# A change to a kernel

A Trainium2 kernel in Tile. Each change is traced through the code before it is run; then its result is given, and at the end why.

## The inputs

From the reference program:

~~~python
kernel_name = 'mk_conv_attn_hybrid_d2_conv_nchw128_12d5b2'
~~~

The reference program's inputs, by name, type and shape:

~~~text
x: float32 [4, 128, 64, 64]
L0_conv_ln_w: float32 [128]
L0_conv_ln_b: float32 [128]
L0_conv_lc_fc1_w: float32 [128, 1, 3, 3]
L0_conv_lc_fc1_b: float32 [128]
L0_conv_lc_ln_w: float32 [128]
L0_conv_lc_ln_b: float32 [128]
L0_conv_lc_fc2_w: float32 [128, 128]
L0_conv_lc_fc2_b: float32 [128]
L0_conv_in_proj_w: float32 [128, 32]
L0_conv_conv1d_w: float32 [64, 4]
L0_conv_conv1d_b: float32 [64]
L0_conv_x_proj_w: float32 [34, 64]
L0_conv_dt_proj_w: float32 [64, 2]
L0_conv_dt_proj_b: float32 [64]
L0_conv_A_log: float32 [64, 16]
L0_conv_D_skip: float32 [64]
L0_conv_out_proj_w: float32 [32, 64]
L0_conv_proj_w: float32 [128, 128]
L0_conv_proj_b: float32 [128]
L0_conv_skip_scale: float32 [1]
L1_attn_W_qkv: float32 [128, 384]
L1_attn_b_qkv: float32 [384]
L1_attn_W_proj: float32 [128, 128]
L1_attn_b_proj: float32 [128]
L1_ffn_router_w: float32 [128, 8]
L1_ffn_router_b: float32 [8]
L1_ffn_expert_w: float32 [8, 128, 128]
L1_ffn_expert_b: float32 [8, 128]
~~~

## The kernel

This version passes the check below. Parts that the changes do not touch are left out, as marked.

~~~python
from collections import deque
from contextlib import ExitStack
import concourse.bass as bass
import concourse.tile as tile
from concourse import mybir
from concourse.masks import make_identity
from concourse._compat import with_exitstack
F32 = mybir.dt.float32
F32R = mybir.dt.float32r
I32 = mybir.dt.int32
AF = mybir.ActivationFunctionType
ALU = mybir.AluOpType
AX = mybir.AxisListType
PSUM = bass.MemoryType.PSUM
P = 128
C = 128
EPS = 1e-5
BLK = 512
NT = BLK // P
IMG = 64
DI = 64
NST = 16
DH = 32
NH = 4
NE = 8
ATT_SCALE = 1.0 / (128.0**0.5)
SCORE_MAX = 50.0
VALUE_MAX = 1e12
@with_exitstack
def conv_mamba_attn_moe_kernel(ctx: ExitStack, tc: tile.TileContext, t: dict):
    nc = tc.nc
    x, out = t["x"], t["out"]
    B, _, L = x.shape
    NB = L // BLK
    NTILE = L // P
    ROWS = BLK // IMG
    const = ctx.enter_context(tc.tile_pool(name="const", bufs=1))
    small = ctx.enter_context(tc.tile_pool(name="small", bufs=4))
    dram = ctx.enter_context(tc.tile_pool(name="dram", bufs=2, space=bass.MemoryType.DRAM))
    tsave = dram.tile([B, P, NTILE * C], F32, name="tsave", bufs=1)
    setup = ExitStack()
    scratch = setup.enter_context(tc.tile_pool(name="scratch", bufs=1))
    def load(name, shape=None, src=None, eng=nc.sync, pool=const):
        src = t[name] if src is None else src
        w = pool.tile(list(shape or src.shape), F32, name=f"w_{name}")
        eng.dma_start(out=w, in_=src)
        return w
    ident = const.tile([P, P], F32, name="ident")
    make_identity(nc, ident)
    ones = const.tile([1, P], F32, name="ones")
    nc.gpsimd.memset(ones, 1.0)
    mhalf = const.tile([P, NT], F32, name="mhalf")
    nc.gpsimd.memset(mhalf, -0.5)
    rev = const.tile([P, NE], F32, name="rev")
# ... lines 55 to 69 left out
    taps = const.tile([P, 9, P], F32, name="taps")
    for k in range(9):
        nc.vector.tensor_scalar_mul(taps[:, k, :], ident, fc1w[:, k : k + 1])
    inxc = const.tile([P, 2, P], F32, name="inxc")
# ... lines 74 to 76 left out
    amat = const.tile([P, NST], F32, name="amat")
    nc.scalar.activation(amat, alog, AF.Exp)
    nc.vector.tensor_scalar_mul(amat, amat, -1.0)
    wdt = const.tile([P, P], F32, name="wdt")
    crow = const.tile([P, C], F32, name="crow")
    general = const.tile([1, 1], I32, name="general")
    with (
        tc.tile_pool(name="bound", bufs=1) as bd,
        tc.tile_pool(name="ps_w", bufs=2, space=PSUM) as ps_w,
    ):
        pw = ps_w.tile([P, P], F32, name="pw")
        nc.tensor.matmul(pw, lhsT=xdt, rhs=dtT, start=True, stop=True)
        nc.vector.tensor_copy(wdt, pw)
        pw = ps_w.tile([P, P], F32, name="pw")
        nc.tensor.matmul(pw[0:1, :], lhsT=bvc, rhs=wp, start=True, stop=True)
        crow1 = bd.tile([1, C], F32, name="crow1")
        nc.vector.tensor_add(crow1, pw[0:1, :], bp)
        pw = ps_w.tile([P, P], F32, name="pw")
        nc.tensor.matmul(pw, lhsT=ones, rhs=crow1, start=True, stop=True)
        nc.vector.tensor_copy(crow, pw)
        sq = bd.tile([P, 2 * NH + 1], F32, name="sq")
        nc.vector.memset(sq, 0.0)
        bsq = bd.tile([DH, 2 * NH], F32, name="bsq")
        for i, (w, bias) in enumerate(((wqn, bqn), (wkn, bkn))):
            for h in range(NH):
                r = slice(DH * h, DH * h + DH)
                pw = ps_w.tile([P, P], F32, name="pw")
                nc.tensor.matmul(pw[0:DH, 0:DH], lhsT=w[:, r], rhs=w[:, r], start=True, stop=True)
                g = bd.tile([DH, DH], F32, name="g", bufs=2)
                nc.vector.tensor_copy(g, pw[0:DH, 0:DH])
                pw = ps_w.tile([P, P], F32, name="pw")
# ... lines 108 to 110 left out
                k = NH * i + h
                nc.vector.tensor_reduce(sq[0:DH, k : k + 1], g, AX.X, ALU.add)
                nc.vector.tensor_copy(bsq[:, k : k + 1], bias[r, :])
        nc.vector.tensor_mul(bsq, bsq, bsq)
        g = bd.tile([P, C], F32, name="gv")
        nc.vector.tensor_mul(g, wv, wv)
        nc.vector.tensor_reduce(sq[:, 2 * NH : 2 * NH + 1], g, AX.X, ALU.add)
        col1 = bd.tile([P, 1], F32, name="col1")
        nc.vector.memset(col1, 1.0)
        pw = ps_w.tile([P, P], F32, name="pw")
        nc.tensor.matmul(pw[0:1, 0 : 2 * NH + 1], lhsT=col1, rhs=sq, start=True, stop=True)
        norm = bd.tile([1, 2 * NH + 1], F32, name="norm")
        nc.vector.tensor_copy(norm, pw[0:1, 0 : 2 * NH + 1])
        pw = ps_w.tile([P, P], F32, name="pw")
        nc.tensor.matmul(pw[0:1, 0 : 2 * NH], lhsT=col1[0:DH, :], rhs=bsq, start=True, stop=True)
        bnorm = bd.tile([1, 2 * NH], F32, name="bnorm")
        nc.vector.tensor_copy(bnorm, pw[0:1, 0 : 2 * NH])
        power = bd.tile([1, 4 * NH], F32, name="power")
        nc.gpsimd.memset(power[:, 0 : 2 * NH], 0.125)
        nc.gpsimd.memset(power[:, 2 * NH :], 0.5)
        wn = bd.tile([1, 2 * NH], F32, name="wn")
        nc.gpsimd.tensor_tensor(wn, norm[:, 0 : 2 * NH], power[:, 0 : 2 * NH], ALU.pow)
        nc.gpsimd.tensor_tensor(bnorm, bnorm, power[:, 2 * NH :], ALU.pow)
        most = bd.tile([1, 2 * NH], F32, name="most")
        nc.vector.scalar_tensor_tensor(most, wn, 1.001 * float(C) ** 0.5, bnorm, ALU.mult, ALU.add)
        score = bd.tile([1, NH], F32, name="score")
        nc.vector.tensor_mul(score, most[:, 0:NH], most[:, NH:])
        fine = bd.tile([1, NH + 1], F32, name="fine")
# ... lines 139 to 142 left out
        ok = bd.tile([1, 1], F32, name="ok")
        nc.vector.tensor_reduce(ok, fine, AX.X, ALU.min)
        nc.vector.tensor_scalar(ok, ok, -1.0, 1.0, ALU.mult, ALU.add)
        nc.vector.tensor_copy(general, ok)
    setup.close()
    def any_scores(whole, tok):
        wq, wk, bq, bk, bv, bp = (load(k, pool=whole) for k in ("wq", "wk", "bq", "bk", "bv", "bp"))
        def normalised(src, psum):
            st = small.tile([P, NT, 6], F32, name="st")
            mv = small.tile([P, NT, 2], F32, name="mv")
            for j in range(NT):
                nc.vector.bn_stats(out=st[:, j, :], in_=src[:, j, :])
            for j in range(NT):
                nc.vector.bn_aggr(out=mv[:, j, :], in_=st[:, j, :])
            rs = small.tile([P, NT], F32, name="rs")
            nc.gpsimd.tensor_scalar_add(rs, mv[:, :, 1], EPS)
            nc.gpsimd.tensor_tensor(rs, rs, mhalf, ALU.pow)
            xt = tok.tile([P, NT, C], F32, name="xt")
            for j in range(NT):
                nc.vector.tensor_scalar(
                    xt[:, j, :], src[:, j, :], mv[:, j, 0:1], rs[:, j : j + 1], ALU.subtract, ALU.mult
                )
            return transposed(xt, psum)
        def transposed(src, psum):
            ps = psum.tile([P, BLK], F32, tag="work", name="ps_t")
            for j in range(NT):
                nc.tensor.transpose(ps[:, j * P : (j + 1) * P], src[:, j, :], ident)
            return ps
        def summed(ps, terms):
            for i, (lhsT, rhs) in enumerate(terms):
                nc.tensor.matmul(ps, lhsT=lhsT, rhs=rhs, start=i == 0, stop=i == len(terms) - 1)
        def experts(o, t_tok, xf, lg):
            if True:
                with (
                    tc.tile_pool(name="moe", bufs=2) as moe,
                    tc.tile_pool(name="ps_ex", bufs=2, space=PSUM) as ps_ex,
                    tc.tile_pool(name="ps_moe", bufs=2, space=PSUM) as psum,
                ):
                    wide = [P, NTILE, NE]
                    def routed(name, last=NE):
                        return moe.tile([P, NTILE, last], F32, name=name, bufs=1)
# ... lines 184 to 187 left out
                    nc.scalar.activation(pr, pr, AF.Exp)
                    nc.vector.tensor_reduce(m, pr, AX.X, ALU.add)
                    nc.vector.reciprocal(m, m)
                    nc.vector.tensor_mul(pr, pr, m.to_broadcast(wide))
                    revb = rev[:, None, :].to_broadcast(wide)
                    def largest(src, tag):
                        top, f, pick = routed(f"top{tag}", 1), routed(f"f{tag}", 1), routed(f"pick{tag}")
                        nc.vector.tensor_reduce(top, src, AX.X, ALU.max)
                        nc.vector.tensor_tensor(pick, src, top.to_broadcast(wide), ALU.is_equal)
                        nc.vector.tensor_mul(pick, pick, revb)
                        nc.vector.tensor_reduce(f, pick, AX.X, ALU.max)
                        nc.vector.tensor_tensor(pick, pick, f.to_broadcast(wide), ALU.is_equal)
                        return top, pick
                    top1, pick1 = largest(pr, 1)
                    rest = routed("rest")
                    nc.vector.scalar_tensor_tensor(rest, pick1, -2.0, pr, ALU.mult, ALU.add)
                    top2, pick2 = largest(rest, 2)
                    nc.vector.tensor_add(pick1, pick1, pick2)
# ... lines 206 to 210 left out
                    for i in range(NB):
                        for j in range(NT):
                            k = NT * i + j
                            ex = ps_ex.tile([P, NE, C], F32, name="ex")
# ... lines 215 to 222 left out
                            for e in range(NE):
                                nc.vector.scalar_tensor_tensor(
                                    acc, ex[:, e, :], pr[:, k, e : e + 1], acc, ALU.mult, ALU.add
                                )
                        ps = psum.tile([P, BLK], F32, tag="work", name="ps_p")
# ... lines 228 to 231 left out
                        prT = moe.tile([NE, BLK], F32, name="prT")
                        nc.scalar.copy(prT, ps[0:NE, :])
                        ps = psum.tile([P, BLK], F32, tag="work", name="ps_f")
# ... lines 235 to 240 left out
                        res = moe.tile([P, BLK], F32, name="res")
                        nc.scalar.copy(res, ps)
                        nc.sync.dma_start(out=o[:, i * BLK : (i + 1) * BLK], in_=res)
        def layer1_any(o, t_tok, xa):
            with ExitStack() as es:
                att = es.enter_context(tc.tile_pool(name="att", bufs=1))
                qT = [att.tile([P, L], F32, name=f"qT{hp}") for hp in range(2)]
                kT = [att.tile([P, L], F32, name=f"kT{hp}") for hp in range(2)]
                v = att.tile([P, NTILE, NH, 2 * DH], F32, name="v")
                nc.gpsimd.memset(v[:, :, :, DH:], 1.0)
                lg = att.tile([P, NTILE, NE], F32, name="lg")
                with tc.tile_pool(name="ps_qkv", bufs=4, space=PSUM) as psum:
                    for i in range(NB):
                        s = slice(i * BLK, (i + 1) * BLK)
                        for hp in range(2):
                            for dst, w, bias in ((qT, wq, bq), (kT, wk, bk)):
                                ps = psum.tile([P, BLK], F32, tag="work", name="ps_qk")
# ... lines 258 to 261 left out
                        ps = psum.tile([P, NT, NH, DH], F32, tag="work", name="ps_v")
# ... lines 263 to 268 left out
                xf = whole.tile([P, L], F32, tag="xcm", name="xf")
                with (
                    tc.tile_pool(name="sm", bufs=2) as sm,
                    tc.tile_pool(name="ps_sc", bufs=3, space=PSUM) as ps_sc,
                    tc.tile_pool(name="ps_av", bufs=1, space=PSUM) as ps_av,
                    tc.tile_pool(name="ps_att", bufs=1, space=PSUM) as psum,
                ):
                    def row_max(qb):
                        mx = sm.tile([P, NH, NT, NB], F32, name="mx")
                        for hp in range(2):
                            for j in range(NT):
                                k = NT * qb + j
                                for kb in range(NB):
                                    sc = ps_sc.tile([P, 2, BLK], F32, tag="sc", name="sc1")
# ... lines 283 to 293 left out
                        neg = sm.tile([P, NH, NT], F32, name="neg")
                        nc.vector.tensor_reduce(neg, mx, AX.X, ALU.max, negate=True)
                        for h in range(NH):
                            r = 64 * (h % 2) + DH
                            ps = psum.tile([P, BLK], F32, tag="work", name="ps_m")
# ... lines 299 to 306 left out
                    def attended(qb, sums):
                        s = slice(qb * BLK, (qb + 1) * BLK)
                        for hp in range(2):
                            av = ps_av.tile([P, BLK], F32, name="av")
                            for k in range(NTILE):
                                sc = ps_sc.tile([P, 2, BLK], F32, tag="sc", name="sc2")
# ... lines 313 to 318 left out
                                pT = sm.tile([P, 2, BLK], F32, name="pT")
# ... lines 320 to 326 left out
                            avs = sm.tile([P, BLK], F32, name=f"avs{hp}")
                            nc.scalar.copy(avs, av)
                            sums.append(avs)
                    def closed(qb, sums):
                        ao = tok.tile([P, NT, NH, DH], F32, name="ao", bufs=1)
                        for j in range(NT):
                            ps = psum.tile([P, NH, 2 * DH], F32, tag="work", name="ps_a")
# ... lines 334 to 338 left out
                            rden = small.tile([P, NH, 1], F32, name="rden")
# ... lines 340 to 343 left out
                        aT = sm.tile([P, BLK], F32, name="aT", bufs=1)
                        nc.scalar.copy(aT, transposed(ao.rearrange("p j h d -> p j (h d)"), psum))
                        ps = psum.tile([P, NT, C], F32, tag="work", name="ps_o")
# ... lines 347 to 351 left out
                        ps = psum.tile([P, NT, NE], F32, tag="work", name="ps_r")
# ... lines 353 to 364 left out
                    for qb in range(NB):
                        ahead = row_max(qb + 1) if qb + 1 < NB else iter(())
                        sums = []
                        for _ in attended(qb, sums):
                            next(ahead, None)
                        for _ in ahead:
                            pass
                        closed(qb, sums)
                experts(o, t_tok, xf, lg)
        return layer1_any, normalised
    last = {}
    def queued(ins):
        e = ins.ins.engine
        if e in last:
            tc.add_manual_dep(
                ins.ins, last[e],
                mybir.DependencyInfo(mybir.DependencyClass.NoSync, mybir.DependencyReason.DATA),
                reason="order",
            )
        last[e] = ins.ins.name
        return ins
    class Queue:
        def __init__(self, engine):
            self.engine = engine
        def __getattr__(self, name):
            op = getattr(self.engine, name)
            return lambda *args, **kw: queued(op(*args, **kw))
    tensor, vector, scalar, gpsimd, sync = (
        Queue(e) for e in (nc.tensor, nc.vector, nc.scalar, nc.gpsimd, nc.sync)
    )
    def mm(out, lhsT, rhs, start=True, stop=True):
        tensor.matmul(out, lhsT=lhsT, rhs=rhs, start=start, stop=stop)
    def summed(ps, terms):
        for i, (lhsT, rhs) in enumerate(terms):
            mm(ps, lhsT, rhs, i == 0, i == len(terms) - 1)
    outgoing = []
    def send(out, in_, slots=1):
        outgoing.append([slots, out, in_])
    def flush():
        for entry in outgoing:
            entry[0] -= 1
            if entry[0] == 0:
                sync.dma_start(out=entry[1], in_=entry[2])
        outgoing[:] = [entry for entry in outgoing if entry[0]]
    main = ExitStack()
    def pool(name, bufs=1, space=None):
        return main.enter_context(
            tc.tile_pool(name=name, bufs=bufs, **({} if space is None else {"space": space}))
        )
    mix, att, side = pool("mix"), pool("att"), pool("side")
    ps_sc, ps_av, ps_y = pool("ps_sc", 2, PSUM), pool("ps_av", 1, PSUM), pool("ps_y", 1, PSUM)
    ps_work = pool("ps_work", 1, PSUM)
    def work(lane, shape=None):
        return ps_work.tile(shape or [P, BLK], F32, tag=f"work{lane}", name=f"ps_{lane}")
    def tmp(lane, name, shape=None):
        return side.tile(shape or [P, BLK], F32, tag=f"tmp{lane}", name=name, bufs=4)
    def transposed(lane, src):
        ps = work(lane)
        for j in range(NT):
            tensor.transpose(ps[:, j * P : (j + 1) * P], src[:, j, :], ident)
        return ps
    def by_tile(src):
        return src.rearrange("p (j c) -> p j c", c=P)
    def normalised(lane, src):
        st = small.tile([P, NT, 6], F32, name=f"st{lane}")
        mv = small.tile([P, NT, 2], F32, name=f"mv{lane}")
        for j in range(NT):
            vector.bn_stats(out=st[:, j, :], in_=src[:, j, :])
        for j in range(NT):
            vector.bn_aggr(out=mv[:, j, :], in_=st[:, j, :])
        rs = small.tile([P, NT], F32, name=f"rs{lane}")
        gpsimd.tensor_scalar_add(rs, mv[:, :, 1], EPS)
        gpsimd.tensor_tensor(rs, rs, mhalf, ALU.pow)
        shift = small.tile([P, NT], F32, name=f"shift{lane}")
        gpsimd.tensor_mul(shift, mv[:, :, 0], rs)
        gpsimd.tensor_scalar_mul(shift, shift, -1.0)
        yield
        yield "early"
        xt = tmp(lane, "xt", [P, NT, C])
        for j in range(NT):
            scalar.activation(
                xt[:, j, :], src[:, j, :], AF.Identity, bias=shift[:, j : j + 1],
                scale=rs[:, j : j + 1],
            )
        yield
        return xt
    group_of, y0_of, xn_of, pairs_of, in_of, gated, kqv = {}, {}, {}, {}, {}, {}, {}
    IMAGE = "p (r w) -> p r w"
    def load_x(src, i, name):
        xs = side.tile([P, BLK], F32, tag="xs", name=name, bufs=4)
        sync.dma_start(out=xs, in_=src[:, i * BLK : (i + 1) * BLK])
        return xs
    def group_norm(b):
        gst = small.tile([P, NB, 6], F32, name="gst", bufs=1)
        ahead = [load_x(x[b], i, "xg") for i in range(2)]
        yield
        yield
        for i in range(0, NB, 2):
            now = ahead
            if i + 2 < NB:
                ahead = [load_x(x[b], i + 2 + u, "xg") for u in range(2)]
            yield
            for u in range(2):
                vector.bn_stats(out=gst[:, i + u, :], in_=now[u])
            yield
        gmv = small.tile([P, 2], F32, name="gmv", bufs=1)
        vector.bn_aggr(out=gmv, in_=gst)
        ps = work("Y")
        mm(ps[:, 0:1], gmat, gmv[:, 0:1])
        yield
        gm = small.tile([P, 1], F32, name="gm", bufs=2)
        vector.tensor_copy(gm, ps[:, 0:1])
        gd = small.tile([P, 1], F32, name="gd", bufs=1)
        vector.tensor_sub(gd, gmv[:, 0:1], gm)
        gv = small.tile([P, 1], F32, name="gv", bufs=1)
        vector.scalar_tensor_tensor(gv, gd, gd, gmv[:, 1:2], ALU.mult, ALU.add)
        yield
        ps = work("Y")
        mm(ps[:, 0:1], gmat, gv)
        yield
        gr = small.tile([P, 1], F32, name="gr", bufs=2)
        vector.tensor_scalar_add(gr, ps[:, 0:1], EPS)
        gpsimd.tensor_tensor(gr, gr, mhalf[:, 0:1], ALU.pow)
        group_of[b] = gm, gr
        yield
    def first_norm(b, i, lane):
        gn = load_x(x[b], i, "gn")
        yield
        gm, gr = group_of[b]
        yield
        yield
        vector.tensor_scalar(gn, gn, gm, gr, ALU.subtract, ALU.mult)
        yield
        ps = transposed(lane, by_tile(gn))
        yield
        xt = yield from normalised(lane, by_tile(ps))
        ps = transposed(lane, xt).rearrange(IMAGE, w=IMG)
        yield
        y0 = mix.tile([P, ROWS + 2, IMG + 2], F32, name="y0", bufs=4)
        gpsimd.memset(y0[:, :, 0:1], 0.0)
        gpsimd.memset(y0[:, :, IMG + 1 : IMG + 2], 0.0)
        inner = slice(1, 1 + IMG)
        scalar.activation(y0[:, 1 : 1 + ROWS, inner], ps, AF.Identity, bias=lnb, scale=lnw)
        if i == 0:
            gpsimd.memset(y0[:, 0, inner], 0.0)
        else:
            above = y0_of[b, i - 1]
            scalar.activation(
                above[:, ROWS + 1, inner], ps[:, 0, :], AF.Identity, bias=lnb, scale=lnw
            )
            gpsimd.tensor_copy(y0[:, 0, inner], above[:, ROWS, inner])
        if i == NB - 1:
            gpsimd.memset(y0[:, ROWS + 1, inner], 0.0)
        y0_of[b, i] = y0
        yield
    def y0_rows(b, i, dr=1, dc=1):
        return y0_of[b, i][:, dr : dr + ROWS, dc : dc + IMG]
    def conv(b, i):
        cm = tmp("Y", "cm")
        h = work("Y") if b == 0 else cm
        hr = h.rearrange(IMAGE, w=IMG)
        def tap(k):
            y0 = y0_rows(b, i, k // 3, k % 3)
            w = fc1w[:, k : k + 1]
            if b == 0:
                mm(hr, taps[:, k, :], y0, k == 0, k == 8)
            elif k == 0:
                vector.tensor_scalar(hr, y0, w, fc1b, ALU.mult, ALU.add)
            else:
                vector.scalar_tensor_tensor(hr, y0, w, hr, ALU.mult, ALU.add)
        for k in range(0, 9, 2):
            if b:
                yield
            tap(k)
            if k < 8:
                tap(k + 1)
            if b == 0:
                yield
                if k == 8:
                    scalar.activation(cm, h, AF.Identity, bias=fc1b)
            yield
        ps = transposed("Y", by_tile(cm))
        yield
        xt = yield from normalised("Y", by_tile(ps))
        ps = transposed("Y", xt)
        yield
        g = tmp("Y", "g")
        scalar.activation(g, ps, AF.Gelu, bias=lcb, scale=lcw)
        yield
        ps = work("Y")
        mm(ps, fc2T, g)
        yield
        cm = tmp("Y", "cm")
        vector.scalar_tensor_tensor(
            cm.rearrange(IMAGE, w=IMG), ps.rearrange(IMAGE, w=IMG), fc2b, y0_rows(b, i),
            ALU.add, ALU.add,
        )
        yield
        ps = transposed("Y", by_tile(cm))
        yield
        xt = yield from normalised("Y", by_tile(ps))
        ps = transposed("Y", xt)
        yield
        xn = mix.tile([P, 3 + BLK], F32, name="xn", bufs=3)
        scalar.activation(xn[:, 3:], ps, AF.Identity, bias=lnb, scale=lnw)
        if i == 0:
            gpsimd.memset(xn[:, 0:3], 0.0)
        else:
            gpsimd.tensor_copy(xn[:, 0:3], xn_of[b, i - 1][:, BLK : BLK + 3])
        xn_of[b, i] = xn
        pairs = mix.tile([P, 2, 2 + BLK], F32, name="pairs")
        for p in range(2):
            for late in range(2):
                send(
                    pairs[DI * late : DI * late + DI, p, :],
                    xn[DI * p : DI * p + DI, late : late + 2 + BLK],
                )
        pairs_of[b, i] = pairs
        yield
        yield
        yield
    def inputs(b, i, p):
        xn, pairs = xn_of[b, i], pairs_of[b, i]
        r = slice(DI * p, DI * p + DI)
        ps = work("Y")
        summed(ps, [(inxc[:, j, :], pairs[:, p, 2 * j : 2 * j + BLK]) for j in range(2)])
        pz = work("X")
        mm(pz, inz[r, :], xn[r, 3 : 3 + BLK])
        yield
        xin = mix.tile([P, BLK], F32, name="xin", bufs=2)
        scalar.activation(xin, ps, AF.Silu, bias=cb)
        zs = mix.tile([P, BLK], F32, name="zs", bufs=4)
        scalar.activation(zs, pz, AF.Silu)
        yield
        pb = work("X")
        mm(pb[0:DI, :], wbc, xin)
        ps = work("Y")
        mm(ps, wdt, xin)
        yield
        bc = tmp("Y", "bc")[0:DI, :]
        scalar.copy(bc, pb[0:DI, :])
        bcd = dram.tile([2, NST, 2 * BLK], F32, name="bcd", bufs=4)
        send(bcd.rearrange("c n (k q) -> (c n k) q", k=2), bc, 2)
        e = tmp("Y", "e")
        scalar.activation(e, ps, AF.Abs, bias=dtb)
        scalar.activation(e, e, AF.Exp, scale=-1.0)
        ln = tmp("Y", "ln")
        scalar.activation(ln, e, AF.Ln, bias=1.0)
        delta = mix.tile([P, BLK], F32, name="delta", bufs=2)
        scalar.activation(delta, ps, AF.Relu, bias=dtb)
        yield
        yield
        du = mix.tile([P, BLK], F32, name="du", bufs=2)
        lost = du
        gpsimd.tensor_scalar(lost, e, 1.0, -1.0, ALU.add, ALU.add)
        gpsimd.tensor_sub(lost, e, lost)
        gpsimd.tensor_add(ln, ln, lost)
        gpsimd.tensor_add(delta, delta, ln)
        gpsimd.tensor_mul(du, delta, xin)
        in_of[b, i, p] = xin, zs, delta, du, bcd
        yield
        yield
        yield
    states = [mix.tile([P, 2, NST], F32, name=f"state{k}") for k in range(2)]
    def fetched(b, i, p, n):
        bcd = in_of[b, i, p][4]
        w = mix.tile([P, 2, BLK], F32, name="rows", bufs=4)
        sync.dma_start(
            out=w.rearrange("p k q -> p (k q)"),
            in_=bcd[:, n, :][None].to_broadcast([DI, 2, 2 * BLK]),
        )
        return w
    def decayed(b, i, p, n):
        da = mix.tile([P, BLK], F32, name="da", bufs=2)
        scalar.activation(da, in_of[b, i, p][2], AF.Exp, scale=amat[:, n : n + 1])
        return da
    def scan(b, i, p, n, w, da):
        du = in_of[b, i, p][3]
        h = mix.tile([P, BLK], F32, name="h", bufs=3)
        vector.tensor_mul(h, w[:, 0, :], du)
        vector.tensor_tensor_scan(
            out=h, data0=da, data1=h, initial=0.0 if i == 0 else states[b % 2][:, p, n : n + 1],
            op0=ALU.mult, op1=ALU.add,
        )
        hc = mix.tile([P, BLK], F32, name="hc", bufs=5)
        vector.tensor_mul(hc, w[:, 1, :], h)
        return h, hc
    def scanned(b, i, p, y):
        xin, zs, delta, du, bcd = in_of.pop((b, i, p))
        vector.scalar_tensor_tensor(xin, xin, dsk, y, ALU.mult, ALU.add)
        gpsimd.tensor_mul(zs, xin, zs)
        gated[b, i, p] = zs
    vst = side.tile([P, NH, NT, 2 * DH], F32, name="vst")
    gpsimd.memset(vst[:, :, :, DH:], 1.0)
    def closed(b, i):
        if i == 0:
            kqv[b] = [], [], [], dram.tile([P, NTILE * C], F32, name="td")
        kd, qd, vd, td = kqv[b]
        j, u = divmod(i, 2)
        if u == 0:
            kd.append(dram.tile([P, 2, 2 * BLK], F32, name=f"kd{j}"))
            qd.append(dram.tile([P, 2, 2, 2 * BLK], F32, name=f"qd{j}"))
            vd.append(dram.tile([NH, 2, P, NT * 2 * DH], F32, name=f"vd{j}"))
        kd, qd, vd, sj = kd[j], qd[j], vd[j], slice(u * BLK, (u + 1) * BLK)
        s = slice(i * BLK, (i + 1) * BLK)
        cm = tmp("X", "cm")
        vector.scalar_tensor_tensor(
            cm.rearrange(IMAGE, w=IMG), xn_of[b, i][:, 3:].rearrange(IMAGE, w=IMG), skip,
            y0_rows(b, i), ALU.mult, ALU.add,
        )
        xr = load_x(t["xtok"][b], i, "xr")
        yield
        yield
        ps = work("X")
        for p in range(2):
            r = slice(DI * p, DI * p + DI)
            mm(ps[r, :], wout[:, p, r], gated.pop((b, i, p)))
        yield
        vector.tensor_add(cm, ps, cm)
        gpsimd.tensor_add(by_tile(xr), by_tile(xr), projb[:, None, :].to_broadcast([P, NT, C]))
        yield
        ps = transposed("X", by_tile(cm))
        yield
        xt = yield from normalised("X", by_tile(ps))
        ps = transposed("X", xt)
        yield "early"
        f = tmp("X", "f")
        scalar.activation(f, ps, AF.Identity, bias=lnb, scale=lnw)
        yield
        ps = work("X", [P, NT, C])
        for j in range(NT):
            mm(ps[:, j, :], f[:, j * P : (j + 1) * P], projT)
        yield
        tt = side.tile([P, NT, C], F32, name="tt")
        vector.tensor_add(tt, ps, by_tile(xr))
        send(tsave[b][:, s], tt.rearrange("p j c -> p (j c)"), 2)
        xt = yield from normalised("X", tt)
        tr = tmp("X", "tr", [P, NT, C])
        gpsimd.tensor_add(tr, tt, crow[:, None, :].to_broadcast([P, NT, C]))
        send(td[:, s], tr.rearrange("p j c -> p (j c)"), 2)
        ps = transposed("X", xt)
        yield "early"
        xa = tmp("X", "xa")
        scalar.copy(xa, ps)
        yield
        for d, w, bias in ((kd, wkn, bkn), (qd, wqn, bqn)):
            ps = work("X")
            mm(ps, w, xa)
            yield
            hi = side.tile([P, BLK], F32R, name="hi", bufs=2)
            scalar.activation(hi, ps, AF.Identity, bias=bias)
            lo = side.tile([P, BLK], F32R, name="lo", bufs=2)
            vector.scalar_tensor_tensor(
                lo, ps, bias, hi.bitcast(F32), ALU.add, ALU.subtract
            )
            for half, w in enumerate((hi, lo)):
                w = w.bitcast(F32)
                if len(d.shape) == 4:
                    send(d[:, :, half, sj], w[:, None, :].to_broadcast([P, 2, BLK]))
                else:
                    send(d[:, half, sj], w)
            yield
        ps = work("X", [P, NT, NH, DH])
        for j in range(NT):
            mm(ps[:, j].rearrange("p h d -> p (h d)"), xa[:, j * P : (j + 1) * P], wv)
        yield
        vector.tensor_copy(vst[:, :, :, 0:DH], ps.rearrange("p j h d -> p h j d"))
        send(vd[:, u].rearrange("h p q -> p h q"), vst.rearrange("p h j d -> p h (j d)"))
        yield
        yield
        yield
    STEP, PART = 2, 8
    def queries(b, qp, h):
        qs = att.tile([P, 2 * BLK], F32R, name="qs", bufs=2)
        src = kqv[b][1][qp][DH * h : DH * h + DH].rearrange("d a r l -> (d a r) l")
        sync.dma_start(out=qs.bitcast(F32), in_=src)
        return qs
    def keys(b, h, k):
        ks = att.tile([P, PART * P], F32R, name="ks", bufs=3)
        src = kqv[b][0][k][DH * h : DH * h + DH].rearrange("d a l -> (d a) l")
        sync.dma_start(
            out=ks.bitcast(F32), in_=src[:, None, :].to_broadcast([2 * DH, 2, PART * P])
        )
        return ks
    def values(b, h, k):
        v = att.tile([P, PART // NT, NT, 2 * DH], F32, name="v", bufs=3)
        sync.dma_start(
            out=v.rearrange("p i j d -> p i (j d)"),
            in_=kqv[b][2][k][h].rearrange("i p q -> p i q"),
        )
        return v
    RUNS = (
        (0, (0, 1)), (1, (0, 1)), (2, (0, 1, 2)), (0, (2,)), (0, (3,)), (1, (2, 3)), (2, (3,)),
        (3, (0, 1, 2, 3)),
    )
    def quarters_ready(b, *quarters):
        return all(("closed", b, 2 * j + 1) in done for j in quarters)
    def attention(b):
        seen, parts = [], []
        for q, ks in RUNS:
            final = sum(len(k) for p, k in seen if p == q) + len(ks) == NB // 2
            for h in range(NH):
                for k in ks:
                    parts.append((q, h, k, k == ks[0], k == ks[-1], any(p == q for p, _ in seen), final))
            seen.append((q, ks))
        def load(part, qs=None):
            q, h, k, first, _, more, _ = part
            prev = None
            if qs is None:
                qs = queries(b, q, h)
            if first and more:
                prev = att.tile([P, BLK], F32, name="prev", bufs=2)
                sync.dma_start(out=prev, in_=partial.pop((b, q, h)))
            return qs, keys(b, h, k), values(b, h, k), prev
        ahead = None
        for at, part in enumerate(parts):
            q, h, k, first, last, _, final = part
            if ahead is None:
                while not quarters_ready(b, q, k):
                    yield None
                ahead = load(part)
# ... lines 786 to 791 left out
            for g in range(0, PART, STEP):
                if g >= STEP and ahead is None and at + 1 < len(parts):
                    nxt = parts[at + 1]
                    if quarters_ready(b, nxt[0], nxt[2]):
                        ahead = load(nxt, qs if nxt[:2] == (q, h) and not nxt[3] else None)
                pTs = []
                for j in range(g, g + STEP):
                    sc = ps_sc.tile([P, 2, BLK], F32, name="sc")
# ... lines 800 to 804 left out
                    pT = att.tile([P, 2, BLK], F32, name="pT", bufs=4)
                    scalar.activation(pT, sc, AF.Exp, scale=ATT_SCALE)
                    pTs.append((v[:, j // NT, j % NT, :], pT))
                yield (
                    b, q, h, pTs, first and g == 0, last and g + STEP == PART, prev, final,
                )
    sums, partial, total, inverse, later = [None], {}, {}, {}, deque()
    def weighted(group):
        b, q, h, pTs, first, last, prev, final = group
        if first:
            sums[0] = ps_av.tile([P, BLK], F32, name="av")
        av = sums[0]
        for k, (v, pT) in enumerate(pTs):
            for u in range(2):
                mm(
                    av[64 * u : 64 * u + 2 * DH, :], v, pT[:, u, :],
                    first and k == 0, last and k == STEP - 1,
                )
        if last:
            avs = att.tile([P, BLK], F32, name="avs", bufs=2)
# ... lines 825 to 827 left out
            if not final:
                partial[b, q, h] = dram.tile([P, BLK], F32, name=f"avd{q}{h}")
                send(partial[b, q, h], avs, 3)
                return
            if h == 0:
                total[b, q] = dram.tile([2, 2, NH, DH, BLK], F32, name=f"total{q}")
# ... lines 834 to 838 left out
    def inverted(b, q):
        den = small.tile([P, 2 * NH * BLK // P], F32, name="den", bufs=1)
# ... lines 841 to 848 left out
        inverse[b, q] = d = dram.tile([2, NH, BLK], F32, name="inverse")
        send(d.rearrange("u h (a n) -> (u h a) n", n=n), den)
        yield
        for u in range(2):
            lanes["X"].append((
                ("out", b, 2 * q + u), lambda lane, i=2 * q + u: finished(b, i, lane), [],
            ))
        yield
    def finished(b, qb, lane):
# ... lines 858 to 860 left out
        acc = side.tile([P, NT, C], F32, name="acc", bufs=2)
# ... lines 862 to 887 left out
        def routed(name, n=NE):
            return small.tile([P, NT, n], F32, name=f"{name}{lane}", bufs=1)
# ... lines 890 to 901 left out
        def largest(src, tag):
            top, f, pick = routed(f"top{tag}", 1), routed(f"f{tag}", 1), routed(f"pick{tag}")
            vector.tensor_reduce(top, src, AX.X, ALU.max)
            vector.tensor_tensor(pick, src, top.to_broadcast(wide), ALU.is_equal)
            vector.tensor_mul(pick, pick, revb)
            vector.tensor_reduce(f, pick, AX.X, ALU.max)
            vector.tensor_tensor(pick, pick, f.to_broadcast(wide), ALU.is_equal)
            return top, pick
        top1, pick1 = largest(pr, 1)
        rest = routed("rest")
        vector.scalar_tensor_tensor(rest, pick1, -2.0, pr, ALU.mult, ALU.add)
        top2, pick2 = largest(rest, 2)
        vector.tensor_add(pick1, pick1, pick2)
# ... lines 915 to 925 left out
        shares = dram.tile([NE, BLK], F32, name=f"shares{lane}")
        send(shares, prT)
        yield
        def share(e):
            if lane == "X":
                w = side.tile([P, 2, BLK], F32, name="share", bufs=3)
            else:
                w = mix.tile([P, 2, BLK], F32, tag="rows", name="share", bufs=4)
            sync.dma_start(
                out=w.rearrange("p k q -> p (k q)"),
                in_=shares[e : e + 2].rearrange("e q -> (e q)")[None].to_broadcast([P, 2 * BLK]),
            )
            return w
        ps = work(lane)
        mm(ps, eb8, prT, True, False)
        for j in range(NT):
            mm(ps[:, j * P : (j + 1) * P], acc[:, j, :], ident, False, j == NT - 1)
        yield "early"
        res = tmp(lane, "res")
        scalar.copy(res, ps)
        yield
        ahead = deque(share(e) for e in (0, 2))
        yield
        yield
        for e in range(0, NE, 2):
            if e + 4 < NE:
                ahead.append(share(e + 4))
            yield
            w = ahead.popleft()
            if e:
                vector.tensor_add(res, res, ps)
            vector.tensor_mul(w, w, xf[:, None, :].to_broadcast([P, 2, BLK]))
            yield
            ps = work(lane)
            for u in range(2):
                mm(ps, ew[:, e + u, :], w[:, u, :], u == 0, u == 1)
        yield
        vector.tensor_add(res, res, ps)
        send(out[b][:, s], res, 2)
        yield
        yield
        yield
    lanes, done, running = {"X": deque(), "Y": deque()}, set(), {}
    inside, early = {"X": False, "Y": False}, {"X": False, "Y": False}
    def advance(lane, second):
        if inside[lane] != second:
            return False
        while True:
            if lane not in running:
                tasks = lanes[lane] if lanes[lane] or slot < len(units) else lanes["X"]
                if not tasks or not all(k in done for k in tasks[0][2]):
                    return False
                key, stages, _ = tasks.popleft()
                running[lane] = key, stages(lane) if callable(stages) else stages
            key, stages = running[lane]
            try:
                early[lane] = next(stages) == "early"
                inside[lane] = not second
                return True
            except StopIteration:
                assert not second
                done.add(key)
                del running[lane]
    def until(key):
        while key not in done:
            flush()
            count = len(done)
            moved = [
                advance(*half) for half in (("X", True), ("Y", False), ("Y", True), ("X", False))
            ]
            assert any(moved) or len(done) > count, key
    blocks = [(b, i) for b in range(B) for i in range(NB)]
    def before(k, n):
        return [("closed", *blocks[k - n])] if k >= n else []
    X, Y = lanes["X"], lanes["Y"]
    X.append((("y0", *blocks[1]), first_norm(*blocks[1], "X"), [("y0", *blocks[0])]))
    for k in range(-2, len(blocks)):
        if 0 <= k:
            b, i = blocks[k]
            Y.append((("in", b, i, 1), inputs(b, i, 1), [("scan", *blocks[k - 1], 1)] if k else []))
        if k + 2 < len(blocks):
            b, i = blocks[k + 2]
            if i == 0:
                Y.append((("group", b), group_norm(b), []))
            if k + 2 != 1:
                Y.append((("y0", b, i), first_norm(b, i, "Y"), before(k + 2, 4)))
        if 0 <= k + 1 < len(blocks):
            b, i = blocks[k + 1]
            below = [("y0", b, i + 1)] if i < NB - 1 else []
            Y.append((("xn", b, i), conv(b, i), before(k + 1, 3) + below))
            Y.append((
                ("in", b, i, 0), inputs(b, i, 0),
                before(k + 1, 2) + ([("scan", *blocks[k], 0)] if k >= 0 else []),
            ))
    left = [None]
    def attention_groups():
        for b in range(B):
            yield from attention(b)
        left.clear()
    groups = attention_groups()
    units = [(b, i, p, n) for b, i in blocks for p in range(2) for n in range(NST)]
    ALONE = NB // 2 * 2 * NST
    rows, decays, old, due = {}, {}, None, deque()
    even, y_of, waiting, slot = None, {}, None, 0
    while slot < len(units) or due or waiting or left or later or lanes["X"] or running:
        flush()
        for ahead in range(slot if slot == 0 else slot + 3, min(slot + 4, len(units))):
            until(("in", *units[ahead][:3]))
            rows[ahead] = fetched(*units[ahead])
        if old:
            (b, i, p, n), h = old
            if i < NB - 1:
                scalar.copy(states[b % 2][:, p, n : n + 1], h[:, BLK - 1 : BLK])
            old = None
        for ahead in range(slot if slot == 0 else slot + 1, min(slot + 2, len(units))):
            decays[ahead] = decayed(*units[ahead])
        taken = early["X"] and advance("X", True)
        group = next(groups, None)
        if waiting:
            weighted(waiting)
        waiting = group
        if slot < len(units):
            unit = units[slot]
            h, hc = scan(*unit, rows.pop(slot), decays.pop(slot))
            old = unit, h
            b, i, p, n = unit
            if slot < ALONE:
                due.append((slot + 1, unit, hc, n == 0))
            elif n % 2 == 0:
                even = hc
            else:
                gpsimd.tensor_add(even, even, hc)
                due.append((slot + 2, unit, even, n == 1))
        if not taken:
            advance("X", True)
        advance("Y", False)
        while due and due[0][0] <= slot:
            _, unit, term, first = due.popleft()
            b, i, p, n = unit
            if first:
                y_of[b, i, p] = ps_y.tile([P, BLK], F32, name="y")
            mm(y_of[b, i, p], ident, term, first, n == NST - 1)
            if n == NST - 1:
                scanned(b, i, p, y_of.pop((b, i, p)))
                done.add(("scan", b, i, p))
                if p == 1:
                    lanes["X"].appendleft((("closed", b, i), closed(b, i), []))
        advance("Y", True)
        advance("X", False)
        while later and later[0][0] <= slot:
            next(later.popleft()[1])
        slot += 1
    while outgoing:
        flush()
    main.close()
    with tc.If(nc.values_load(general[0:1, 0:1]) > 0):
        again = ExitStack()
        whole = again.enter_context(tc.tile_pool(name="whole", bufs=1))
        tok = again.enter_context(tc.tile_pool(name="tok", bufs=2))
        layer1_any, anew = any_scores(whole, tok)
        with tc.For_i(0, B, 1) as b:
            t_tok = whole.tile([P, NTILE, C], F32, name="t_tok")
            xa = whole.tile([P, L], F32, tag="xcm", name="xa")
            nc.sync.dma_start(
                out=t_tok.rearrange("p k c -> p (k c)"),
                in_=tsave[bass.ds(b, 1)].rearrange("o p q -> (o p) q"),
            )
            with tc.tile_pool(name="ps_again", bufs=4, space=PSUM) as psum:
# ... lines 1094 to 1098 left out
def _laid_out(i):
    import numpy as np
    f = {k: np.asarray(a) for k, a in i.items()}
    c0 = {k[len("L0_conv_") :]: a for k, a in f.items() if k.startswith("L0_conv_")}
    def col(a):
        return a.reshape(-1, 1)
    def row(a):
        return a.reshape(1, -1)
    def twice(a):
        return np.repeat(a, 2, axis=0)
# ... lines 1109 to 1157 left out
def kernel(**inputs):
# ... lines 1159 to 1162 left out
    t = {
        k: nc.dram_tensor(f"in_{k}", a.shape, mybir.dt.from_np(a.dtype), kind="ExternalInput").ap()
        for k, a in laid.items()
    }
    t["out"] = nc.dram_tensor("out", laid["x"].shape, F32, kind="ExternalOutput").ap()
# ... lines 1168 to 1172 left out
~~~

## The check

Each version is built for the chip and then run in the instruction-level simulator with its race detector on. The run must end, and the outputs must be finite and agree with the reference within bounds. A version can fail by a data race, a semaphore race, a deadlock, NaN or inf, wrong values, a read of memory that it has not written, or a refusal by the build. The simulator fills memory that was never written with NaN and refuses most reads of bytes that still belong to an earlier tile. Tile gives a tile its slot at its first write; tiles of one tag take their slots in the order in which the code first writes them, while other ready work may be reordered; a deadlock over slots is found when the kernel is built. The race detector takes semaphore waits and drains, with what follows from them, as order. Queue order serves between TensorE's matmuls and transposes, except in the row-tile case below; on another engine it does not order a compute instruction's write after an earlier compute instruction's read, whatever the distance. It also counts as data races, when nothing orders them, two engines on one PSUM bank and 32-partition quadrant, reads included; two matmuls from different row tiles of one tiling mode into one bank and quadrant; and two Pool instructions in which different Q7 cores both read or both write the same 16 partitions, the cores being counted from each operand's start partition. A wait on an engine's compute instruction covers its earlier compute instructions. Most reads of SBUF or PSUM bytes last written under another tensor's name are refused, padding included.

## Change 1, to the kernel above

~~~diff
--- before.py
+++ after.py
@@ -679,6 +679,7 @@
         for p in range(2):
             r = slice(DI * p, DI * p + DI)
             mm(ps[r, :], wout[:, p, r], gated.pop((b, i, p)))
+        done.add(("freed", b, i))
         yield
         vector.tensor_add(cm, ps, cm)
         gpsimd.tensor_add(by_tile(xr), by_tile(xr), projb[:, None, :].to_broadcast([P, NT, C]))
@@ -996,8 +997,14 @@
             assert any(moved) or len(done) > count, key
     blocks = [(b, i) for b in range(B) for i in range(NB)]
     def before(k, n):
-        return [("closed", *blocks[k - n])] if k >= n else []
+        return [("freed", *blocks[k - n])] if k >= n else []
     X, Y = lanes["X"], lanes["Y"]
+    def upper(k):
+        b, i = blocks[k]
+        if i == 0:
+            Y.append((("group", b), group_norm(b), []))
+        if k != 1:
+            Y.append((("y0", b, i), first_norm(b, i, "Y"), before(k, 4)))
     X.append((("y0", *blocks[1]), first_norm(*blocks[1], "X"), [("y0", *blocks[0])]))
     for k in range(-2, len(blocks)):
         if 0 <= k:
@@ -1005,10 +1012,8 @@
             Y.append((("in", b, i, 1), inputs(b, i, 1), [("scan", *blocks[k - 1], 1)] if k else []))
         if k + 2 < len(blocks):
             b, i = blocks[k + 2]
-            if i == 0:
-                Y.append((("group", b), group_norm(b), []))
-            if k + 2 != 1:
-                Y.append((("y0", b, i), first_norm(b, i, "Y"), before(k + 2, 4)))
+            if k + 2 == 0 or i > 0:
+                upper(k + 2)
         if 0 <= k + 1 < len(blocks):
             b, i = blocks[k + 1]
             below = [("y0", b, i + 1)] if i < NB - 1 else []
@@ -1017,6 +1022,8 @@
                 ("in", b, i, 0), inputs(b, i, 0),
                 before(k + 1, 2) + ([("scan", *blocks[k], 0)] if k >= 0 else []),
             ))
+        if 0 < k + 2 < len(blocks) and blocks[k + 2][1] == 0:
+            upper(k + 2)
     left = [None]
     def attention_groups():
         for b in range(B):
~~~

### Trace

1. The diff, hunk by hunk.
- Hunk 1: `closed` adds the Python key `("freed", b, i)` to `done` right after the two `wout` matmuls. No instruction is added.
- Hunk 2: `before` returns "freed" keys in place of "closed" keys. This touches the gates of `first_norm` (n=4, tag `y0`, bufs=4), `conv` (n=3, tag `xn`, bufs=3) and `inputs(..,0)` (n=2, tag `zs`, bufs=4). A helper `upper` is added.
- Hunk 3: `group_norm` and `first_norm` for the first block of an image b>0 leave the front of trip k.
- Hunk 4: they are appended at the end of trip k, after `conv` and `inputs(..,0)` of the last block of the previous image.

2. What can go wrong. Tile derives the waits from the order of tracing, so values follow the traced order. The `queued` wrapper chains every instruction to the one before it on its engine. The danger is therefore a tile first written in trace order before the last reader of the slot's earlier owner is traced: the write waits for a release that sits behind it in a queue. Each gate is tested for that.

3. Tag `y0`, bufs=4, gate `before(k, 4)`. Tile y0[k] needs the slot of y0[k-4]. Readers of y0[m]:
- the taps and the `fc2b` add in conv(m);
- `gpsimd.tensor_copy(y0[:, 0, inner], above[:, ROWS, inner])` and the write of `above[:, ROWS + 1, inner]` in first_norm(m+1);
- `y0_rows(b, i)` in the first instruction of closed(m).

The last of these comes before the first `yield` of `closed`, and "freed" is added two yields later. Block 4 waits for freed(0), block 5 for freed(1), the last block N-1 for freed(N-5). Every read of y0[k-4] is traced by then.

4. Tag `xn`, bufs=3, gate `before(k + 1, 3)`. xn[m] is read by:
- the `pairs` sends, flushed one slot after being queued, inside the three closing yields of conv(m);
- `mm(pz, inz[r, :], xn[r, 3 : 3 + BLK])` in both `inputs`;
- the halo copy in conv(m+1);
- `xn_of[b, i][:, 3:]` in the first instruction of closed(m).

conv(3) waits for freed(0), which follows that instruction. Both inputs(0,·) precede scan(0,1), which precedes closed(0). conv(1) precedes conv(3) in lane Y. The slot is free in trace order.

5. Tag `zs`, bufs=4, gate `before(k + 1, 2)`. Order of first writes: (0,0), (0,1), (1,0), (1,1), (2,0). The fifth needs the slot of (0,0), last read by `mm(ps[r, :], wout[:, p, r], gated.pop((b, i, p)))`. "freed" is added directly after both matmuls, so inputs(2,0) follows them. The sixth, (2,1), needs the slot of (0,1). It stands behind inputs(2,0) in lane Y, so it is also after freed(0). The same shift holds for every later block. `xin`, `delta` and `du` (bufs=2) are gated by the "scan" keys, which the diff leaves alone.

6. `work("X")` is one PSUM slot that `inputs` also uses (`pz`, `pb`). With the earlier gate inputs(m+2,0) can now start while closed(m) is early in its body. Can `pz` be written between a write and the read of a lane X tile? The main loop order per slot is X second half, Y first half, Y second half, X first half.
- closed, call 1 (X first half, slot s): `cm` and the load of `xr`. Call 2 (X second, s+1): empty. Call 3 (X first, end of s+1): the `wout` matmuls and "freed".
- Slot s+2: call 4 (X second) traces `vector.tensor_add(cm, ps, cm)`, which reads `ps`. Then Y first traces `pz = work("X")` with its matmul, Y second reads it with Silu into `zs`, and X first writes the transposes.
- Slot s+3: X second traces `bn_stats` on those transposes and stops at the first `yield` of `normalised`. The activations that read `src` are two calls away. Y first may now trace `pb = work("X")`.

That last line looks like a cycle, so the parity is recounted.

7. Recount. `xt = yield from normalised("X", by_tile(ps))` has `yield`, `yield "early"`, then the ScalarE activations on `src`, then `yield`. Call 5 (X first, s+2) writes the transposes. Call 6 (X second, s+3) traces the statistics. Call 7 (X first, end of s+3) reaches `yield "early"`. Call 8 (X second, s+4) traces the activations, the last read of that PSUM tile. So the tile is live through Y first of slot s+3. If Y traces `mm(pb[0:DI, :], wbc, xin)` there, `pb` needs the single slot before the activations release it.

8. Is that a cycle, or only a wait? `pb` is written on TensorE and read by `scalar.copy(bc, pb[0:DI, :])`, traced in Y second of s+3. The activations of call 8 are traced in s+4, and `queued` puts them behind that copy on ScalarE. The chain is: the copy waits for the `pb` matmul, the matmul waits for the workX slot, the slot waits for the activations, and the activations are chained behind the copy. That is a closed cycle, if the timing of step 7 occurs.

9. Does lane Y stand at inputs(m+2,0) at that time? closed(m) is put at the front of X when scan(m,1) ends, about the start of the 32 slots of block m+1. The Y order is in(m+1,1), y0(m+3), xn(m+2), in(m+2,0). in(m+1,1) is gated on scan(m,1), so it starts only then: 8 calls, 4 slots. y0(m+3) takes 11 calls and conv about 33 more. in(m+2,0) therefore arrives some 25 slots later, and its old gate was rarely what held it. The steady order does not give the alignment at s+2.

10. But in(m+1,1) starts one slot after closed(m) could: `done.add(("scan", b, i, p))` falls between Y first and Y second of slot s. closed call 1 runs at the end of s. in(m+1,1) writes `pz` in s+1 and `pb` in s+2, both read in the same slot. The transposes of call 5 are written at the end of s+2, after the copy of `pb`. That case is clear by the count, when lane X is idle at s.

11. When X is busy with `finished`, closed(m) starts late, and the one long-lived workX tile in `closed` (this one; `tt`'s `ps` is read at once) can meet an `inputs`. The old gate kept in(m+2,0) out of closed(m) entirely: it waited for the "closed" key. The new gate releases it at call 3. If Y is already waiting there, because closed(m) was delayed 25 slots behind `finished`, the exact timing of steps 6 to 8 follows. A smaller delay can also place `pz` or `pb` in slot s+3. The lines of `finished` that fix its length are left out; the printed part alone has over 20 yields, about 12 slots or more.

12. Could a delay reach 22 to 25 slots? `appendleft` puts closed(m) first, so it waits for at most one running task: the rest of one `finished`, or closed(m-1), which has about 30 calls, 15 slots, and began a block earlier. in(m+2,0) writes workX near slot s0+4+6+17=27. A collision needs closed's window (start+3) there, a delay near 24 slots, so a `finished` of about 48 calls started just before. The printed yields number about 22 plus one `normalised`; 48 is not supported by what is printed.

13. Image boundary, k+2 = (b,0). The new order is xn(b-1,NB-1), in(b-1,NB-1,0), group(b), y0(b,0). conv of the last block has `below = []`, so it needs no y0 of the next image. conv(b,0) in the next trip needs y0(b,0) and y0(b,1), both earlier in Y. `group_of[b]` is set before first_norm(b,0). Here in(m+2,0) arrives 6 slots sooner than in step 12, near slot 21, so a delay near 18 slots would collide. That stays above the printed length of `finished`. The next trip carries group, two `first_norm` and conv; `until` stalls the scan while they are traced, and its gates are all reachable through lane X. Tag `xs` tiles are each read within their own task.

14. Weighing. The `y0`, `xn` and `zs` slots close on the position of `done.add(("freed", b, i))` after their last reads. The riskiest new access is `pb = work("X")` of inputs(m+2,0) inside the live span of closed(m)'s transposes. It is kept apart by the conv task ahead of it in lane Y and by `lanes["X"].appendleft`. A build deadlock is the only fault found, and it needs a delay the printed lines do not show. The forecast is a pass.

Verdict before the run: it passes the check (chance of passing: 66 in 100).

### Result

The version deadlocked.

~~~text
DeadlockException: Deadlock detected!
Tile ps_X_6508 (needed by I-6509, InstMatmult from kernel.py::391) is waiting for a slot of tag 'workX' of pool 'ps_work' (bufs=1); all of that tag's slots are held by ps_X_6464.
If the tiles on a line above must be live at the same time, raise bufs= for their tag or give some of them another tag.
  line 1175, in kernel: with tile.TileContext(nc) as tc:
~~~

## Trying a fix

Steps 7 and 8 found this cycle: I-6509 needs workX for ps_X_6508, likely `pb`, while ps_X_6464, likely the transposes of closed(6), holds it. The late task is in(7,1), however: hunk 4 puts group and y0(8) before it, so `pb` lands in slot s+3.

~~~diff
--- before.py
+++ after.py
@@ -426,5 +426,11 @@
     def by_tile(src):
         return src.rearrange("p (j c) -> p j c", c=P)
+    busy = set()
+    def quiet(lane):
+        while lane in busy:
+            yield
+            yield
     def normalised(lane, src):
+        busy.add(lane)
         st = small.tile([P, NT, 6], F32, name=f"st{lane}")
         mv = small.tile([P, NT, 2], F32, name=f"mv{lane}")
@@ -447,4 +453,5 @@
                 scale=rs[:, j : j + 1],
             )
+        busy.discard(lane)
         yield
         return xt
@@ -585,4 +592,5 @@
         yield
     def inputs(b, i, p):
+        yield from quiet("X")
         xn, pairs = xn_of[b, i], pairs_of[b, i]
         r = slice(DI * p, DI * p + DI)
@@ -597,4 +605,5 @@
         scalar.activation(zs, pz, AF.Silu)
         yield
+        yield from quiet("X")
         pb = work("X")
         mm(pb[0:DI, :], wbc, xin)
~~~

Both writes of workX in `inputs` now wait until lane X has traced the activations that read its PSUM source. Each wait is two yields, so the half-slot parity holds, and lane X moves meanwhile, also inside `until`. No tile or byte is added. in(7,1) shifts by one slot, and in(8,0) behind it. The remaining risk is a long-lived workX tile in the unprinted part of `finished`, or an `xs` overlap in the second image. Chance of passing: 80 in 100.

The patched version passed the check.

The run confirms that the cycle is gone and that no second fault shows; the patched version was not run on a chip. The patch cures the fault. It gives up some overlap: "its PSUM source" is too narrow, since `busy` is also set while `normalised` reads `tt` from SBUF. The guard at the start of `inputs` was not tested alone. No other printed place needs mending.

## Why change 1 failed

The rule comes from the code: `queued` fixes each engine's order as traced, so no reader of a single-slot tile may stand in its queue, directly or through other engines, behind an instruction that waits for the slot's next owner. Here the activations stood behind the copy of `pb`. In the passing kernel the same 33 slots of lane Y ended with in(7,0), so `until` drained them with the scan halted and in(7,1) started one slot after scan(6,1) ended. The moved `upper` tasks escape that `until`.

On a chip. The build stops while the instructions are being ordered, so no program exists and nothing reaches a chip.

The trace in hindsight. Steps 7 and 8 had the cycle right, but at the image boundary only inputs(m+2,0) was tested against it. Step 10 cleared the other call, "in(m+1,1) writes `pz` in s+1 and `pb` in s+2", which takes lane Y to be idle at s. Step 13 never retested that at the boundary. It says "The next trip carries group, two `first_norm` and conv; `until` stalls the scan", yet group and y0(b,0) stand ahead of in(7,1) and behind in(7,0), the key `until` waits for. The printed yields add up to 4+13+4+7+5=33 slots against a block of 32, so in(7,1) starts one slot late with no delay from `finished`. The patched version adds no delay of its own before that start; it holds back `pb`.

Miscounts: `first_norm` has 10 calls, not 11; `conv` 26, not about 33; `closed` 24, not about 30; `finished` prints 17 yields, not about 22. In steady state in(m+2,0) starts at s+23, not 27; at the boundary in(7,0) starts at s+18, five slots sooner, where step 13 has six and "near slot 21". Step 14's "needs a delay the printed lines do not show" is false.

To carry over. When tasks are reordered in a hand-interleaved lane whose engine order is pinned by manual dependencies, recount from the yields the start slot of every task that takes a shared single-slot tag, including the unmoved tasks queued behind the moved ones, and compare it with the other lane's live span of that slot.
